# Gated cross-attention with context layer norm, written in raw Bass as one software pipeline over 128 head-chunk slots, with split float32r matmuls

A Trainium2 kernel in raw Bass, reviewed for correctness before it was run.

## The reference

~~~python
import numpy as np
import jax
import jax.numpy as jnp
def _softmax(x, axis=-1):
    return jax.nn.softmax(x, axis=axis)
def _gelu(x):
    return jax.nn.gelu(x, approximate=True)
def _silu(x):
    return jax.nn.silu(x)
def _sigmoid(x):
    return jax.nn.sigmoid(x)
def _layernorm(x, axis=-1, eps=1e-05):
    m = jnp.mean(x, axis=axis, keepdims=True)
    v = jnp.var(x, axis=axis, keepdims=True)
    return (x - m) / jnp.sqrt(v + eps)
def _scatter_add(tgt, idx, src, axis=0):
    return tgt.at[idx].add(src)
def _segment_sum(src, seg, n):
    return jax.ops.segment_sum(src, seg, n)
kernel_name = 'mk_xattn_seq_d1_seqx_r4_bc1146'
def setup_inputs(seed: int=0):
    np.random.seed(seed)
    _w = jnp.asarray
    def _rec_inputs():
        import jax
        import jax.numpy as jnp
        _rk = jax.random.key(seed)
        x = -0.0003929 + 0.9999 * jax.random.normal(jax.random.fold_in(_rk, 1), (32, 112, 512), jnp.float32)
        _lenS = 112 - jax.random.randint(jax.random.fold_in(_rk, 7), (32,), 0, max(1, 112 // 4) + 1, jnp.int32)
        _lenS2 = 375 - jax.random.randint(jax.random.fold_in(_rk, 8), (32,), 0, max(1, 375 // 4) + 1, jnp.int32)
        _ctx_2048P = jax.random.normal(jax.random.fold_in(_rk, 11), (32, 16, 512), jnp.float32)
        _ctx_2048c = jax.random.dirichlet(jax.random.fold_in(_rk, 511), 0.3 * jnp.ones((16,), jnp.float32), (32, 375))
        _ctx_2048t = jnp.einsum('bsk,bkd->bsd', _ctx_2048c, _ctx_2048P)
        _ctx_2048t = _ctx_2048t * jax.lax.rsqrt(jnp.mean(jnp.square(_ctx_2048t)) + 1e-12) * 0.953939
        ctx_2048 = -8.57375e-05 + 0.999917 * (_ctx_2048t + 0.3 * jax.random.normal(jax.random.fold_in(_rk, 611), (32, 375, 512), jnp.float32))
        _validS = jnp.arange(112)[None, :] < _lenS[:, None]
        _validS2 = jnp.arange(375)[None, :] < _lenS2[:, None]
        _causal = jnp.tril(jnp.ones((112, 112), dtype=bool))
        mask_BxS2_bf1 = jnp.ones((32, 375), dtype=bool)
        return (x, ctx_2048, mask_BxS2_bf1)
    x, ctx_2048, mask_BxS2_bf1 = _rec_inputs()
    def _L0_xattn_setup():
        import jax, jax.numpy as jnp
        import numpy as np
        HIDDEN = 512
        HEADS = 16
        HEAD_DIM = HIDDEN // HEADS
        LN_EPS = 1e-05
        GATE_INIT = 0.5
        def _layer_norm(x, gamma, beta):
            mu = jnp.mean(x, axis=-1, keepdims=True)
            var = jnp.mean(jnp.square(x - mu), axis=-1, keepdims=True)
            return (x - mu) * jax.lax.rsqrt(var + LN_EPS) * gamma + beta
        key = jax.random.key(seed)
        ks = jax.random.split(key, 8)
        B, T_TEXT, T_AUDIO = (4, 512, 375)
        s = 0.02
        return {'hidden_states': jax.random.normal(ks[0], (B, T_TEXT, HIDDEN), jnp.float32), 'audio_kv': jax.random.normal(ks[1], (B, T_AUDIO, HIDDEN), jnp.float32), 'audio_attention_mask': jnp.ones((B, T_AUDIO), dtype=bool), 'Wq': jax.random.normal(ks[2], (HIDDEN, HIDDEN), jnp.float32) * s, 'Wk': jax.random.normal(ks[3], (HIDDEN, HIDDEN), jnp.float32) * s, 'Wv': jax.random.normal(ks[4], (HIDDEN, HIDDEN), jnp.float32) * s, 'Wo': jax.random.normal(ks[5], (HIDDEN, HIDDEN), jnp.float32) * s, 'ln_gamma': jnp.ones((HIDDEN,), jnp.float32), 'ln_beta': jnp.zeros((HIDDEN,), jnp.float32), 'gate': jnp.array([GATE_INIT], jnp.float32)}
    _L0_xattn_all = _L0_xattn_setup()
    _L0_xattn_in = {k: v for k, v in _L0_xattn_all.items() if k in ('Wq', 'Wk', 'Wv', 'Wo', 'ln_gamma', 'ln_beta', 'gate')}
    del _L0_xattn_all
    return {'x': x, 'ctx_2048': ctx_2048, 'mask_BxS2_bf1': mask_BxS2_bf1, 'L0_xattn_Wq': _L0_xattn_in['Wq'], 'L0_xattn_Wk': _L0_xattn_in['Wk'], 'L0_xattn_Wv': _L0_xattn_in['Wv'], 'L0_xattn_Wo': _L0_xattn_in['Wo'], 'L0_xattn_ln_gamma': _L0_xattn_in['ln_gamma'], 'L0_xattn_ln_beta': _L0_xattn_in['ln_beta'], 'L0_xattn_gate': _L0_xattn_in['gate']}
def reference(x, ctx_2048, mask_BxS2_bf1, L0_xattn_Wq, L0_xattn_Wk, L0_xattn_Wv, L0_xattn_Wo, L0_xattn_ln_gamma, L0_xattn_ln_beta, L0_xattn_gate):
    import jax
    import jax.numpy as jnp
    def _L0_xattn_ref(hidden_states, audio_kv, audio_attention_mask, Wq, Wk, Wv, Wo, ln_gamma, ln_beta, gate):
        import jax, jax.numpy as jnp
        import numpy as np
        HIDDEN = 512
        HEADS = 16
        HEAD_DIM = HIDDEN // HEADS
        LN_EPS = 1e-05
        GATE_INIT = 0.5
        def _layer_norm(x, gamma, beta):
            mu = jnp.mean(x, axis=-1, keepdims=True)
            var = jnp.mean(jnp.square(x - mu), axis=-1, keepdims=True)
            return (x - mu) * jax.lax.rsqrt(var + LN_EPS) * gamma + beta
        B, Tt, D = hidden_states.shape
        Ta = audio_kv.shape[1]
        scale = HEAD_DIM ** (-0.5)
        a = _layer_norm(audio_kv, ln_gamma, ln_beta)
        Q = (hidden_states @ Wq.T).reshape(B, Tt, HEADS, HEAD_DIM).transpose(0, 2, 1, 3)
        K = (a @ Wk.T).reshape(B, Ta, HEADS, HEAD_DIM).transpose(0, 2, 1, 3)
        V = (a @ Wv.T).reshape(B, Ta, HEADS, HEAD_DIM).transpose(0, 2, 1, 3)
        scores = jnp.einsum('bhtd,bhsd->bhts', Q, K) * scale
        mask = audio_attention_mask[:, None, None, :]
        scores = jnp.where(mask, scores, jnp.float32(-jnp.inf))
        attn = jax.nn.softmax(scores, axis=-1)
        out = jnp.einsum('bhts,bhsd->bhtd', attn, V)
        out = out.transpose(0, 2, 1, 3).reshape(B, Tt, D)
        out = out @ Wo.T
        return hidden_states + jnp.tanh(gate) * out
    x = _L0_xattn_ref(x, ctx_2048, mask_BxS2_bf1, L0_xattn_Wq, L0_xattn_Wk, L0_xattn_Wv, L0_xattn_Wo, L0_xattn_ln_gamma, L0_xattn_ln_beta, L0_xattn_gate)
    return x
_drawn_inputs = setup_inputs
def setup_inputs(seed=0):
    import zlib
    import numpy as np
    out = dict(_drawn_inputs(seed))
    spreads = {'L0_xattn_ln_gamma': (1.0, 0.6), 'L0_xattn_ln_beta': (0.0, 0.8)}
    factors = {'L0_xattn_Wq': 8.0, 'L0_xattn_Wk': 8.0}
    for name, (base, spread) in spreads.items():
        noise = np.random.default_rng([zlib.crc32(name.encode()), seed]).standard_normal(out[name].shape)
        drawn = base * np.exp(spread * noise) if base else spread * noise
        out[name] = jnp.asarray(drawn.astype(out[name].dtype))
    for name, factor in factors.items():
        out[name] = (out[name] * factor).astype(out[name].dtype)
    return out
~~~

## The kernel

A first version; none has passed the check yet.

The kernel computes the whole layer on one core: Q for all batches first, then a five-engine pipeline. Each slot handles four heads of one batch, while the K, V, context-transpose and output work of neighbouring items is interleaved. Gamma is folded into the K and V weights, and beta becomes a per-feature bias. Precision comes from splitting operands into float32r high and low parts and running three matmul passes. All ordering is by hand-placed semaphores, whose counts are affine in the loop register.

~~~python
from contextlib import ExitStack
import concourse.bass as bass
from concourse import mybir
F32 = mybir.dt.float32
F32R = mybir.dt.float32r
U8 = mybir.dt.uint8
ALU = mybir.AluOpType
ACT = mybir.ActivationFunctionType
B, T, S, D = 32, 112, 375, 512
HEADS, HD = 16, 32
KT = D // 128
HC = 128 // HD
ST, SP_ = 3, 125
SE = S + 1
GB = 4
GROUPS = B // GB
GN = GB * T
SLOTS = B * KT
LOOP = 2 * KT
SCALE = float(HD) ** -0.5
EPS = 1e-5
LOWEST = -3.4e38
PASSES = ((0, 0), (0, 1), (1, 0))
def xattn(nc, xT, x, ctx, mask, wqT, wkT, wvT, woT, gamma, beta, gate, out):
    es = ExitStack()
    with es:
        def sb(name, shape, dt=F32):
            return es.enter_context(nc.sbuf_tensor(name, shape, dt))
        def sem(name):
            return es.enter_context(nc.semaphore(name))
        w_kvo = [sb(f"w_{w}", [128, 2, KT, D], F32R) for w in "kvo"]
        wk, wv, wo = w_kvo
        qT = sb("qT", [128, B, KT, T])
        flat = qT[:, :, :, :].rearrange("p b c t -> p (b c t)")
        WN = KT * D
        raw0 = B * KT * T - 4 * WN
        raw_k, raw_v, raw_o, raw_q = [
            flat[:, raw0 + i * WN:raw0 + (i + 1) * WN].rearrange("p (c n) -> p c n", c=KT)
            for i in (1, 2, 3, 0)]
        RAW_GROUP = raw0 // (KT * GN)
        shared_r = sb("shared_r", [128, 2 * WN + 4 * KT * GN], F32R)
        def cut_r(at, *shape):
            n = 1
            for k in shape:
                n *= k
            names = "abcd"[:len(shape)]
            ap = shared_r[:, at:at + n].rearrange(
                f"p ({' '.join(names)}) -> p {' '.join(names)}", **dict(zip(names, shape)))
            return at + n, ap
        at, wq = cut_r(0, 2, KT, D)
        at, xr = cut_r(at, 2, 2, KT, GN)
        at, cT = cut_r(0, 2, 2, KT, SE)
        at, kT = cut_r(at, 2, 2, SE)
        at, qr = cut_r(at, 2, 2, KT, T)
        at, oT = cut_r(at, 2, 2, KT, T)
        shared_f = sb("shared_f", [128, 2 * ST * D + 2 * HC * S + HC * ST * T])
        xraw = shared_f[:, 0:2 * KT * GN].rearrange("p (g c n) -> p g c n", g=2, c=KT)
        v_sb = shared_f[:, 0:2 * ST * D].rearrange("p (b j n) -> p b j n", b=2, j=ST)
        at = 2 * ST * D
        prob = shared_f[:, at:at + 2 * HC * S].rearrange("p (q h s) -> p q h s", q=2, h=HC)
        at += 2 * HC * S
        probT = shared_f[:, at:at + HC * ST * T].rearrange("p (i t) -> p i t", t=T)
        cn = sb("cn", [128, 2, ST, D])
        xy = sb("xy", [128, 2, D])
        mask_u8 = sb("mask_u8", [128, 2, S], U8)
        mask_b = sb("mask_b", [128, 2, S])
        ident = sb("ident", [128, 128])
        gam = sb("gam", [128, KT])
        bet = sb("bet", [128, KT])
        gat = sb("gat", [128, 1])
        bias_kv = sb("bias_kv", [128, 2, KT])
        stats = sb("stats", [128, ST, 6])
        mv = sb("mv", [128, 2, ST, 2])
        half = sb("half", [128, ST])
        vare = sb("vare", [128, ST])
        rs0 = sb("rs0", [128, ST])
        tmp = sb("tmp", [128, ST])
        rstd = sb("rstd", [128, ST])
        nmean = sb("nmean", [128, ST])
        top = sb("top", [128, 2, HC])
        ntop = sb("ntop", [128, 2, HC])
        den = sb("den", [128, 2, HC])
        rden = sb("rden", [128, 2, HC])
        bank = [es.enter_context(nc.psum_tensor(f"bank{i}", [128, 512], F32)) for i in range(8)]
        KPV, VO, PA, PX = 4, 5, 6, 7
        ld_const = sem("ld_const")
        ld_w = {w: sem(f"ld_w{w}") for w in "qkvo"}
        ld_xT = [sem(f"ld_xT{i}") for i in range(2)]
        ld_ctx = [sem(f"ld_ctx{i}") for i in range(2)]
        ld_x = [sem(f"ld_x{i}") for i in range(2)]
        ld_mask = [sem(f"ld_mask{i}") for i in range(2)]
        stored = [sem(f"stored{i}") for i in range(2)]
        ident_done = sem("ident_done")
        ident_step = sem("ident_step")
        pad_done = sem("pad_done")
        wq_hi = sem("wq_hi")
        wq_done = sem("wq_done")
        xr_hi = sem("xr_hi")
        xr_done = sem("xr_done")
        w_hi = sem("w_hi")
        w_done = sem("w_done")
        q_mm = sem("q_mm")
        q_out = sem("q_out")
        bias_mm = sem("bias_mm")
        bias_done = sem("bias_done")
        gate_done = sem("gate_done")
        bn_step = sem("bn_step")
        stats_done = sem("stats_done")
        ln_step = sem("ln_step")
        ln_done = sem("ln_done")
        qr_step = sem("qr_step")
        qr_done = sem("qr_done")
        mask_step = sem("mask_step")
        mask_done = sem("mask_done")
        c_mm = sem("c_mm")
        c_hi = sem("c_hi")
        c_done = sem("c_done")
        k_mm = sem("k_mm")
        k_hi = sem("k_hi")
        k_done = sem("k_done")
        v_mm = sem("v_mm")
        v_done = sem("v_done")
        s_mm = sem("s_mm")
        max_step = sem("max_step")
        max_done = sem("max_done")
        exp_done = sem("exp_done")
        rden_done = sem("rden_done")
        prob_done = sem("prob_done")
        t_mm = [sem(f"t_mm{i}") for i in range(3)]
        t_done = [sem(f"t_done{i}") for i in range(3)]
        pv_mm = sem("pv_mm")
        o_hi = sem("o_hi")
        o_done = sem("o_done")
        y_mm = sem("y_mm")
        y_done = sem("y_done")
        block = es.enter_context(nc.Block())
        xT_v = xT.rearrange("(c p) n -> p c n", p=128)
        ctx_v = ctx.rearrange("b (j p) d -> b p j d", p=SP_)
        wT = {"q": wqT, "k": wkT, "v": wvT, "o": woT}
        def live(i, k, shift, count):
            return not isinstance(i, int) or 0 <= k * i + shift < count
        def slots(engine, slot, first=-1, last=SLOTS // LOOP + 1):
            for i in range(first, 1):
                for r in range(LOOP):
                    slot(i, r)
            with engine.Fori(1, SLOTS // LOOP - 1) as i:
                for r in range(LOOP):
                    slot(i, r)
            for i in range(SLOTS // LOOP - 1, last):
                for r in range(LOOP):
                    slot(i, r)
        def v_item(r):
            b, u = r // KT, r % KT
            return {2: (b + 1, 0), 3: (b + 1, 1), 0: (b, 2), 1: (b, None)}[u]
        @block.sync
        def _(sync):
            def load_xT(i, g):
                sync.dma_start(xraw[:, g, :, :], xT_v[:, :, bass.ds(i * (2 * GN) + g * GN, GN)]) \
                    .then_inc(ld_xT[g], 16)
            def load_w(w, dst):
                sync.dma_start(dst, wT[w].rearrange("(c p) n -> p c n", p=128)).then_inc(ld_w[w], 16)
            def load_ctx(i, c):
                sync.dma_start(cn[0:SP_, c % 2, :, :], ctx_v[i * 2 + c, :, :, :]) \
                    .then_inc(ld_ctx[c % 2], 16)
            def load_mask(i, c):
                sync.dma_start(mask_u8[0:T, c % 2, :],
                               mask[bass.ds(i * 2 + c, 1), :].partition_broadcast(T)
                               .rearrange("p a s -> p (a s)")) \
                    .then_inc(ld_mask[c % 2], 16)
            def load_x(i, c):
                sync.dma_start(xy[0:T, c % 2, :], x[i * 2 + c, :, :]).then_inc(ld_x[c % 2], 16)
            load_w("q", raw_q)
            load_xT(0, 0)
            sync.dma_start(gam[:, :], gamma).then_inc(ld_const, 16)
            sync.dma_start(bet[:, :], beta).then_inc(ld_const, 16)
            sync.dma_start(gat[:, :], gate.partition_broadcast(128)).then_inc(ld_const, 16)
            load_xT(0, 1)
            load_w("k", raw_k)
            load_w("v", raw_v)
            load_w("o", raw_o)
            for b in (0, 1):
                load_ctx(0, b)
                load_mask(0, b)
                load_x(0, b)
            with sync.Fori(1, GROUPS // 2) as i:
                for g in range(2):
                    sync.wait_ge(xr_done, i * 2 + (g - 1))
                    load_xT(i, g)
            def slot(i, r):
                if r % KT:
                    return
                c = r // KT
                if live(i, 2, c + 2, B) and not (isinstance(i, int) and 2 * i + c + 2 < 2):
                    sync.wait_ge(c_mm, i * LOOP + (r + KT))
                    load_ctx(i, c + 2)
                if live(i, 2, c - 1, B):
                    sync.wait_ge(y_done, i * 2 + c)
                    sync.dma_start(out[i * 2 + (c - 1), :, :], xy[0:T, (c + 1) % 2, :]) \
                        .then_inc(stored[(c + 1) % 2], 16)
                    if live(i, 2, c + 1, B):
                        sync.wait_ge(stored[(c + 1) % 2], (i + c) * 16)
                        load_x(i, c + 1)
                if live(i, 2, c + 2, B) and not (isinstance(i, int) and 2 * i + c + 2 < 2):
                    sync.wait_ge(mask_done, i * 2 + (c + 1))
                    load_mask(i, c + 2)
            slots(sync, slot)
            sync.wait_ge(stored[0], 16 * (B // 2))
            sync.wait_ge(stored[1], 16 * (B // 2))
        @block.gpsimd
        def _(pool):
            pool.memset(ident[:, :], 0.0).then_inc(ident_step, 1)
            pool.memset(half[:, :], -0.5).then_inc(ident_step, 1)
            pool.wait_ge(ident_step, 2)
            pool.affine_select(out=ident[:, :], in_=ident[:, :], compare_op=ALU.not_equal, fill=1.0,
                               base=0, pattern=[[-1, 128]], channel_multiplier=1) \
                .then_inc(ident_done, 1)
            def split_q(i, c):
                src = qT[:, bass.ds(i * 2 + c, 1), :, :].rearrange("p a c t -> p (a c) t")
                if not (isinstance(i, int) and 2 * i + c < 2):
                    pool.wait_ge(s_mm, i * LOOP + (c - 1) * KT)
                pool.tensor_copy(qr[:, c % 2, 0, :, :], src).then_inc(qr_step, 1)
                pool.wait_ge(qr_step, i * 2 + (c + 1))
                pool.tensor_tensor(qr[:, c % 2, 1, :, :], src, qr[:, c % 2, 0, :, :].bitcast(F32),
                                   ALU.subtract).then_inc(qr_done, 1)
            def convert_mask(i, c):
                m = mask_b[0:T, c % 2, :]
                pool.wait_ge(ld_mask[c % 2], (i + c // 2 + 1) * 16)
                if not (isinstance(i, int) and 2 * i + c < 2):
                    pool.wait_ge(max_done, i * LOOP + (c - 1) * KT)
                pool.tensor_scalar(m, mask_u8[0:T, c % 2, :], -1.0, 3e38, ALU.add, ALU.mult) \
                    .then_inc(mask_step, 1)
                pool.wait_ge(mask_step, i * 2 + (c + 1))
                pool.tensor_scalar(m, m, 3e38, None, ALU.mult).then_inc(mask_done, 1)
            def normalise(i, c):
                STEPS = 8
                done = [i * (2 * STEPS) + c * STEPS]
                def then(ins):
                    ins.then_inc(ln_step, 1)
                    done[0] = done[0] + 1
                    pool.wait_ge(ln_step, done[0])
                P = SP_
                pool.wait_ge(stats_done, i * 2 + (c + 1))
                then(pool.tensor_scalar(nmean[:P, :], mv[:P, c % 2, :, 0], -1.0, None, ALU.mult))
                then(pool.tensor_scalar(vare[:P, :], mv[:P, c % 2, :, 1], EPS, None, ALU.add))
                then(pool.tensor_tensor(rs0[:P, :], vare[:P, :], half[:P, :], ALU.pow))
                then(pool.tensor_tensor(tmp[:P, :], vare[:P, :], rs0[:P, :], ALU.mult))
                then(pool.tensor_tensor(tmp[:P, :], tmp[:P, :], rs0[:P, :], ALU.mult))
                then(pool.tensor_scalar(tmp[:P, :], tmp[:P, :], -0.5, 1.5, ALU.mult, ALU.add))
                then(pool.tensor_tensor(rstd[:P, :], tmp[:P, :], rs0[:P, :], ALU.mult))
                for j in range(ST):
                    last = pool.tensor_scalar(cn[:P, c % 2, j, :], cn[:P, c % 2, j, :],
                                              nmean[:P, j:j + 1], rstd[:P, j:j + 1],
                                              ALU.add, ALU.mult)
                last.then_inc(ln_step, 1)
                done[0] = done[0] + 1
                pool.wait_ge(ln_step, done[0])
                pool.sem_inc(ln_done, 1)
            def slot(i, r):
                if r % KT:
                    return
                c = r // KT
                if live(i, 2, c + 1, B):
                    split_q(i, c + 1)
                    convert_mask(i, c + 1)
                if live(i, 2, c + 2, B):
                    normalise(i, c + 2)
            pool.wait_ge(q_out, GROUPS)
            pool.memset(cT[:, :, :, :, S:SE].rearrange("p a b c s -> p (a b c) s").bitcast(F32), 0.0) \
                .then_inc(pad_done, 1)
            slots(pool, slot)
        @block.scalar
        def _(act):
            act.wait_ge(ld_const, 48)
            act.activation(gat[:, :], gat[:, :], ACT.Tanh).then_inc(gate_done, 1)
            for w, raw, dst in (("k", raw_k, wk), ("v", raw_v, wv), ("o", raw_o, wo)):
                act.wait_ge(ld_w[w], 16)
                for k in range(KT):
                    scale = 1.0 if w == "o" else gam[:, k:k + 1]
                    act.activation(dst[:, 0, k, :], raw[:, k, :], ACT.Copy, scale=scale) \
                        .then_inc(w_hi, 1)
            def q_group(i, g):
                for m in range(KT):
                    act.wait_ge(q_mm, i * (2 * KT) + (g * KT + m + 1))
                    dst = qT[:, bass.ds(i * (2 * GB) + g * GB, GB), m, :]
                    last = act.activation(dst, bank[KT * g + m][:, 0:GN]
                                          .rearrange("p (b t) -> p b t", t=T), ACT.Copy)
                last.then_inc(q_out, 1)
            q_group(0, 0)
            q_group(0, 1)
            act.wait_ge(bias_mm, 1)
            act.activation(bias_kv[:, :, :].rearrange("p w m -> p (w m)"), bank[0][:, 0:2 * KT],
                           ACT.Copy).then_inc(bias_done, 1)
            act.wait_ge(wq_done, KT)
            act.wait_ge(w_done, 3 * KT)
            with act.Fori(1, GROUPS // 2) as i:
                for g in range(2):
                    q_group(i, g)
            def slot(i, r):
                if live(i, LOOP, r - 2, SLOTS):
                    p, u = (r - 2) // KT % 2, (r - 2) % KT
                    act.wait_ge(pv_mm, i * LOOP + (r - 1))
                    act.activation(oT[:, p, 0, u, :], bank[KPV][:, 0:T], ACT.Identity,
                                   bias=bias_kv[:, 1, u:u + 1]).then_inc(o_hi, 1)
                if live(i, LOOP, r + 5, SLOTS):
                    p, k = (r + 5) // KT % 2, (r + 5) % KT
                    act.wait_ge(c_mm, i * LOOP + (r + 6))
                    act.activation(cT[:, p, 0, k, 0:S], bank[PX][:, 0:S], ACT.Copy).then_inc(c_hi, 1)
                transposed(i, r, 0)
                if live(i, LOOP, r, SLOTS):
                    act.wait_ge(max_done, i * LOOP + (r + 1))
                    for h in range(HC):
                        last = act.activation(prob[0:T, r % 2, h, :], prob[0:T, r % 2, h, :], ACT.Exp,
                                              bias=ntop[0:T, r % 2, h:h + 1], scale=SCALE,
                                              accum_out=den[0:T, r % 2, h:h + 1])
                    last.then_inc(exp_done, 1)
                if live(i, LOOP, r + 1, SLOTS):
                    q, u = (r + 1) % 2, (r + 1) % KT
                    act.wait_ge(k_mm, i * LOOP + (r + 2))
                    act.activation(kT[:, q, 0, :], bank[KPV][:, 0:SE], ACT.Identity,
                                   bias=bias_kv[:, 0, u:u + 1]).then_inc(k_hi, 1)
                transposed(i, r, 2)
                c, j = v_item(r)
                if j is not None and live(i, 2, c, B):
                    act.wait_ge(v_mm, i * (2 * ST) + (c * ST + j + 1))
                    act.activation(v_sb[0:SP_, c % 2, j, :], bank[VO][0:SP_, :], ACT.Copy) \
                        .then_inc(v_done, 1)
            def transposed(i, r, g):
                if live(i, LOOP, r - 1, SLOTS):
                    act.wait_ge(t_mm[g], i * LOOP + r)
                    if not isinstance(i, int) or LOOP * i + r - 1 > 0:
                        act.wait_ge(pv_mm, i * LOOP + (r - 1))
                    act.activation(probT[0:SP_, HC * g:HC * g + HC, :].rearrange("p i t -> p (i t)"),
                                   bank[PA][0:SP_, 0:HC * T], ACT.Copy).then_inc(t_done[g], 1)
            slots(act, slot)
        @block.vector
        def _(dve):
            def split(src, hi, lo, s_hi, count, s_done):
                dve.tensor_copy(hi, src).then_inc(s_hi, 1)
                dve.wait_ge(s_hi, count)
                dve.tensor_tensor(lo, src, hi.bitcast(F32), ALU.subtract).then_inc(s_done, 1)
            dve.wait_ge(ld_w["q"], 16)
            for k in range(KT):
                split(raw_q[:, k, :], wq[:, 0, k, :], wq[:, 1, k, :], wq_hi, k + 1, wq_done)
            def x_group(i, g):
                dve.wait_ge(ld_xT[g], (i + 1) * 16)
                if not isinstance(i, int) or i > 0:
                    dve.wait_ge(q_mm, i * (2 * KT) + (g - 1) * KT)
                split(xraw[:, g, :, :], xr[:, g, 0, :, :], xr[:, g, 1, :, :],
                      xr_hi, i * 2 + (g + 1), xr_done)
            x_group(0, 0)
            x_group(0, 1)
            for n, (w, raw, dst) in enumerate((("k", raw_k, wk), ("v", raw_v, wv), ("o", raw_o, wo))):
                for k in range(KT):
                    dve.wait_ge(w_hi, n * KT + k + 1)
                    scale = 1.0 if w == "o" else gam[:, k:k + 1]
                    dve.scalar_tensor_tensor(dst[:, 1, k, :], raw[:, k, :], scale,
                                             dst[:, 0, k, :].bitcast(F32), ALU.mult, ALU.subtract) \
                        .then_inc(w_done, 1)
            with dve.Fori(1, GROUPS // 2) as i:
                for g in range(2):
                    x_group(i, g)
            def slot(i, r):
                if live(i, LOOP, r - 2, SLOTS):
                    p, u = (r - 2) // KT % 2, (r - 2) % KT
                    dve.wait_ge(o_hi, i * LOOP + (r - 1))
                    dve.scalar_tensor_tensor(oT[:, p, 1, u, :], bank[KPV][:, 0:T],
                                             bias_kv[:, 1, u:u + 1], oT[:, p, 0, u, :].bitcast(F32),
                                             ALU.add, ALU.subtract).then_inc(o_done, 1)
                if live(i, LOOP, r + 5, SLOTS):
                    p, k = (r + 5) // KT % 2, (r + 5) % KT
                    dve.wait_ge(c_hi, i * LOOP + (r + 6))
                    dve.tensor_tensor(cT[:, p, 1, k, 0:S], bank[PX][:, 0:S],
                                      cT[:, p, 0, k, 0:S].bitcast(F32), ALU.subtract) \
                        .then_inc(c_done, 1)
                if live(i, LOOP, r, SLOTS):
                    q, c = r % 2, r // KT
                    if r % KT == 0:
                        dve.wait_ge(mask_done, i * 2 + (c + 1))
                    dve.wait_ge(s_mm, i * LOOP + (r + 1))
                    if not isinstance(i, int) or LOOP * i + r >= 2:
                        dve.wait_ge(t_mm[2], i * LOOP + (r - 1))
                    for h in range(HC):
                        dve.tensor_tensor_reduce(
                            out=prob[0:T, q, h, :], in0=bank[h][0:T, 0:S], in1=mask_b[0:T, c, :],
                            scale=1.0, scalar=LOWEST, op0=ALU.add, op1=ALU.max,
                            accum_out=top[0:T, q, h:h + 1]).then_inc(max_step, 1)
                    dve.wait_ge(max_step, i * (LOOP * HC) + (r + 1) * HC)
                    dve.tensor_scalar(ntop[0:T, q, :], top[0:T, q, :], -SCALE, None, ALU.mult) \
                        .then_inc(max_done, 1)
                if live(i, LOOP, r - 1, SLOTS):
                    dve.wait_ge(t_mm[1], i * LOOP + r)
                    if not isinstance(i, int) or LOOP * i + r - 1 > 0:
                        dve.wait_ge(pv_mm, i * LOOP + (r - 1))
                    dve.tensor_copy(probT[0:SP_, HC:2 * HC, :].rearrange("p i t -> p (i t)"),
                                    bank[PX][0:SP_, 0:HC * T]).then_inc(t_done[1], 1)
                if live(i, LOOP, r + 1, SLOTS):
                    q, u = (r + 1) % 2, (r + 1) % KT
                    dve.wait_ge(k_hi, i * LOOP + (r + 2))
                    dve.scalar_tensor_tensor(kT[:, q, 1, :], bank[KPV][:, 0:SE],
                                             bias_kv[:, 0, u:u + 1], kT[:, q, 0, :].bitcast(F32),
                                             ALU.add, ALU.subtract).then_inc(k_done, 1)
                if live(i, LOOP, r, SLOTS):
                    q = r % 2
                    dve.wait_ge(exp_done, i * LOOP + (r + 1))
                    dve.reciprocal(rden[0:T, q, :], den[0:T, q, :]).then_inc(rden_done, 1)
                    dve.wait_ge(rden_done, i * LOOP + (r + 1))
                    for h in range(HC):
                        last = dve.tensor_scalar(prob[0:T, q, h, :], prob[0:T, q, h, :],
                                                 rden[0:T, q, h:h + 1], None, ALU.mult)
                    last.then_inc(prob_done, 1)
                if r % KT == 0 and live(i, 2, r // KT + 2, B):
                    c = r // KT + 2
                    dve.wait_ge(ld_ctx[c % 2], (i + c // 2 + 1) * 16)
                    if not (isinstance(i, int) and 2 * i + c < 2):
                        dve.wait_ge(ln_done, i * 2 + (c - 1))
                    for j in range(ST):
                        dve.bn_stats(stats[0:SP_, j, :], cn[0:SP_, c % 2, j, :]).then_inc(bn_step, 1)
                    dve.wait_ge(bn_step, i * (2 * ST) + (c + 1) * ST)
                    for j in range(ST):
                        last = dve.bn_aggr(mv[0:SP_, c % 2, j, :], stats[0:SP_, j, :])
                    last.then_inc(stats_done, 1)
                if r % KT == 1 and live(i, 2, r // KT - 1, B):
                    c = r // KT - 1
                    if r == 1:
                        dve.wait_ge(ld_x[1], i * 16)
                    else:
                        dve.wait_ge(ld_x[0], (i + 1) * 16)
                    dve.wait_ge(gate_done, 1)
                    dve.wait_ge(y_mm, i * 2 + (c + 1))
                    dve.scalar_tensor_tensor(xy[0:T, c % 2, :], bank[VO][0:T, :], gat[0:T, 0:1],
                                             xy[0:T, c % 2, :], ALU.mult, ALU.add) \
                        .then_inc(y_done, 1)
            slots(dve, slot)
        @block.tensor
        def _(pe):
            def product(dst, pairs, s_done=None):
                for k, (l, m) in enumerate(pairs):
                    last = pe.matmul(dst, l, m, start=(k == 0), stop=(k == len(pairs) - 1))
                return last
            def q_group(i, g):
                pe.wait_ge(xr_done, i * 2 + (g + 1))
                if not isinstance(i, int) or i > 0:
                    pe.wait_ge(q_out, i * 2 + (g - 1))
                for m in range(KT):
                    product(bank[KT * g + m][:, 0:GN],
                            [(wq[:, a, k, 128 * m:128 * m + 128], xr[:, g, c, k, :])
                             for k in range(KT) for a, c in PASSES]).then_inc(q_mm, 1)
            pe.wait_ge(wq_done, KT)
            q_group(0, 0)
            q_group(0, 1)
            pe.wait_ge(ld_w["k"], 16)
            pe.wait_ge(ld_w["v"], 16)
            pe.wait_ge(ld_const, 48)
            pe.wait_ge(q_out, 1)
            for w, raw in enumerate((raw_k, raw_v)):
                for m in range(KT):
                    last = product(bank[0][:, KT * w + m:KT * w + m + 1],
                                   [(raw[:, k, 128 * m:128 * m + 128], bet[:, k:k + 1])
                                    for k in range(KT)])
            last.then_inc(bias_mm, 1)
            pe.wait_ge(bias_done, 1)
            with pe.Fori(1, GROUPS // 2) as i:
                for g in range(2):
                    q_group(i, g)
            def transpose_probs(i, r, g):
                for e in range(HC):
                    h, j = divmod(HC * g + e, ST)
                    last = pe.transpose(bank[PX if g == 1 else PA][0:SP_, e * T:(e + 1) * T],
                                        prob[0:T, (r - 1) % 2, h, SP_ * j:SP_ * j + SP_],
                                        ident[0:T, 0:T])
                last.then_inc(t_mm[g], 1)
            def slot(i, r):
                here = live(i, LOOP, r, SLOTS)
                before = live(i, LOOP, r - 1, SLOTS)
                if here:
                    c, u, q = r // KT, r % KT, r % 2
                    if u == 0:
                        pe.wait_ge(qr_done, i * 2 + (c + 1))
                    pe.wait_ge(k_done, i * LOOP + (r + 1))
                    if not isinstance(i, int) or LOOP * i + r > 0:
                        pe.wait_ge(max_done, i * LOOP + r)
                    for k, (a, d) in enumerate(PASSES):
                        for h in range(HC):
                            rows = slice(HD * h, HD * h + HD)
                            last = pe.matmul(bank[h][0:T, 0:SE], qr[rows, c, a, u, :], kT[rows, q, d, :],
                                             start=(k == 0), stop=(k == len(PASSES) - 1))
                    last.then_inc(s_mm, 1)
                if before:
                    pe.wait_ge(prob_done, i * LOOP + r)
                    if not isinstance(i, int) or LOOP * i + r - 1 > 0:
                        pe.wait_ge(t_done[2], i * LOOP + (r - 1))
                    transpose_probs(i, r, 0)
                    pe.wait_ge(c_done, i * LOOP + (r + 6) if live(i, LOOP, r + 5, SLOTS) else SLOTS)
                    if not live(i, LOOP, r + 5, SLOTS):
                        pe.wait_ge(t_done[1], i * LOOP + (r - 1))
                    transpose_probs(i, r, 1)
                if live(i, LOOP, r + 1, SLOTS):
                    c, u, q = (r + 1) // KT, (r + 1) % KT, (r + 1) % 2
                    if u == 0:
                        pe.wait_ge(c_done, i * LOOP + (c + 1) * KT)
                        pe.wait_ge(pad_done, 1)
                        pe.wait_ge(w_done, 3 * KT)
                    if live(i, LOOP, r - 2, SLOTS):
                        pe.wait_ge(o_done, i * LOOP + (r - 1))
                    elif not isinstance(i, int) or LOOP * i + r >= 0:
                        pe.wait_ge(k_done, i * LOOP + (r + 1))
                    product(bank[KPV][:, 0:SE],
                            [(wk[:, a, k, 128 * u:128 * u + 128], cT[:, c % 2, d, k, :])
                             for k in range(KT) for a, d in PASSES]).then_inc(k_mm, 1)
                if before:
                    pe.wait_ge(t_done[0], i * LOOP + r)
                    transpose_probs(i, r, 2)
                c, j = v_item(r)
                if j is not None and live(i, 2, c, B):
                    pe.wait_ge(c_done, i * LOOP + (c + 1) * KT)
                    if not (isinstance(i, int) and 2 * i + c == 0 and j == 0):
                        pe.wait_ge(v_done, i * (2 * ST) + (c * ST + j))
                    if j == 0 and (not isinstance(i, int) or 2 * i + c >= 2):
                        pe.wait_ge(y_done, i * 2 + (c - 1))
                    product(bank[VO][0:SP_, :],
                            [(cT[:, c % 2, d, k, SP_ * j:SP_ * j + SP_], wv[:, a, k, :])
                             for k in range(KT) for a, d in PASSES]).then_inc(v_mm, 1)
                if r % KT == 1 and live(i, 2, r // KT - 1, B):
                    c = r // KT - 1
                    pe.wait_ge(o_done, i * LOOP + (c + 1) * KT)
                    if live(i, 2, c + 1, B):
                        pe.wait_ge(v_done, i * (2 * ST) + (c + 2) * ST)
                    else:
                        pe.wait_ge(y_done, i * 2 + c)
                    product(bank[VO][0:T, :],
                            [(oT[:, c % 2, a, k, :], wo[:, d, k, :])
                             for k in range(KT) for a, d in PASSES]).then_inc(y_mm, 1)
                if before:
                    c, u = (r - 1) // KT, (r - 1) % KT
                    for g in range(3):
                        pe.wait_ge(t_done[g], i * LOOP + r)
                    if u == 0:
                        pe.wait_ge(v_done, i * (2 * ST) + (c + 1) * ST)
                    if live(i, LOOP, r + 1, SLOTS):
                        pe.wait_ge(k_done, i * LOOP + (r + 2))
                    else:
                        pe.wait_ge(k_done, SLOTS)
                        pe.wait_ge(o_done, i * LOOP + (r - 1))
                    for j in range(ST):
                        for h in range(HC):
                            col = HD * (HC * u + h)
                            last = pe.matmul(bank[KPV][HD * h:HD * h + HD, 0:T],
                                             v_sb[0:SP_, c % 2, j, col:col + HD],
                                             probT[0:SP_, ST * h + j, :],
                                             start=(j == 0), stop=(j == ST - 1))
                    last.then_inc(pv_mm, 1)
                if live(i, LOOP, r + 6, SLOTS):
                    c, k = (r + 6) // KT, (r + 6) % KT
                    pe.wait_ge(ln_done, i * 2 + (c + 1))
                    if before:
                        pe.wait_ge(t_done[1], i * LOOP + r)
                    elif not isinstance(i, int) or LOOP * i + r + 6 > 0:
                        pe.wait_ge(c_done, i * LOOP + (r + 6))
                    for j in range(ST):
                        last = pe.transpose(bank[PX][:, SP_ * j:SP_ * j + SP_],
                                            cn[0:SP_, c % 2, j, 128 * k:128 * k + 128],
                                            ident[0:SP_, 0:SP_])
                    last.then_inc(c_mm, 1)
            pe.wait_ge(ident_done, 1)
            pe.wait_ge(q_out, GROUPS)
            slots(pe, slot)
def kernel(x, ctx_2048, mask_BxS2_bf1, L0_xattn_Wq, L0_xattn_Wk, L0_xattn_Wv, L0_xattn_Wo,
           L0_xattn_ln_gamma, L0_xattn_ln_beta, L0_xattn_gate):
    import numpy as np
    import concourse.bacc as bacc
    from concourse.bass_utils import run_bass_kernel_spmd
    x = np.ascontiguousarray(x)
    arrays = {
        "in_xT": np.ascontiguousarray(x.reshape(B * T, D).T),
        "in_x": x,
        "in_ctx": np.ascontiguousarray(ctx_2048),
        "in_mask": np.ascontiguousarray(mask_BxS2_bf1).view(np.uint8),
        "in_wqT": np.ascontiguousarray(np.asarray(L0_xattn_Wq).T),
        "in_wkT": np.ascontiguousarray(np.asarray(L0_xattn_Wk).T),
        "in_wvT": np.ascontiguousarray(np.asarray(L0_xattn_Wv).T),
        "in_woT": np.ascontiguousarray(np.asarray(L0_xattn_Wo).T),
        "in_gamma": np.ascontiguousarray(np.asarray(L0_xattn_ln_gamma).reshape(KT, 128).T),
        "in_beta": np.ascontiguousarray(np.asarray(L0_xattn_ln_beta).reshape(KT, 128).T),
        "in_gate": np.ascontiguousarray(L0_xattn_gate),
    }
    nc = bacc.Bacc("TRN2", target_bir_lowering=False, num_devices=1)
    args = [nc.dram_tensor(n, a.shape, mybir.dt.from_np(a.dtype), kind="ExternalInput").ap()
            for n, a in arrays.items()]
    out = nc.dram_tensor("out", (B, T, D), F32, kind="ExternalOutput").ap()
    xattn(nc, *args, out)
    return run_bass_kernel_spmd(nc, [arrays], core_ids=[0]).results[0]["out"]
~~~

## The check

The check is the build for the chip, then a run in the instruction-level simulator with its race detector on. The run must end, and the outputs must be finite and agree with the reference within bounds. The ways it can end:

A. it passes
B. a data race: two accesses to the same memory (SBUF, PSUM or DRAM) that nothing orders, a PSUM bank conflict among them
C. a semaphore race: a wait that different increments can meet, or an increment or clear that is not ordered with a wait and can change what the wait sees
D. deadlock or hang: instructions wait on each other for ever, whether the build finds the cycle, the simulator stops, or the run times out
E. NaN or inf turns up in an output or on the way
F. wrong values: finite, but they differ from the reference by more than the check allows
G. a read of memory that was never written or still holds another tile's data, or an access out of bounds
H. the build refuses the kernel: no space, an operand or instruction that the hardware rules do not allow, or a check of the builder such as low-precision accumulation
I. the chip stops the program with an error

## The review, before the run

Write n = 8i+r for the slot number; static trips cover n = -8..7 and 120..135, and the dynamic loop covers 8..119.

**KPV bank (K product and PV).** In slot n, PE writes K item n+1, then PV item n-1.
- The K product waits `o_done >= n-1`, so PV item n-2 is drained. For n = 0 and 1 it waits `k_done >= n+1` instead.
- PV waits `k_done >= n+2`, so both ACT and DVE have left the bank.
- In the tail (n = 127, 128) the waits become `k_done >= 128` and `o_done >= n-1`. Closed.
- The four open PV groups lie in separate quadrants, so each `start=(j == 0)` clears only its own bits.

**PX bank.** The order is context item n+5, prob transposes g=1, context item n+6. The waits `c_done >= n+6` and `t_done[1] >= n` separate them. From n = 123 the alternative wait `t_done[1] >= n-1` takes over. Closed.

**PA and VO.** In PA, g=0 waits `t_done[2] >= n-1` and g=2 waits `t_done[0] >= n`. In VO, V for batch b runs in slots 4b-2, 4b-1 and 4b, and y for batch b-2 in slot 4b-3. `y_done >= b-1`, `v_done >= 3b+j` and `v_done >= 3(batch+2)` cover the handovers between these, except that the last y waits `y_done >= 31` instead.

**Score banks 0–3.** `max_done >= n` precedes item n. Each row tile has its own bank.

**SBUF reuse.**
- `prob[q]`: DVE waits `t_mm[2] >= n-1`, so item n-2 is fully transposed.
- `probT`: all three copies wait `pv_mm >= n-1`.
- `kT`, `cT`, `oT`, `v_sb`: the PE increment that releases the writer follows the last PE reader in program order. For example, context item 4b comes after K item 4b-5 in slot 4b-6.
- `qr` and `mask_b` wait `s_mm` and `max_done >= 4(b-1)`. `mv` waits `ln_done >= b-1`.
- `xy`: store, wait `stored >= (i+c)*16`, reload. The counts match for both parities.

**Overlaid regions.** Group 3 of Q (elements 5376..7168) is the first to reach raw weights at 6144. ACT waits `wq_done`, `w_done` and `bias_mm` before group 2. `shared_r` changes use after all Q products, through `q_mm` or `q_out`; its second layout ends at 11104 of 11264. V starts at slot -2 without a direct `w_done` wait, but PE's `q_out >= GROUPS` implies ACT's `w_done >= 12`.

**Same-engine dependences.** `max_step`, `bn_step`, `rden_done`, `qr_step`, `mask_step` and `ln_step` guard reads of fresh results. ACT's read of `bias_kv` follows `q_mm >= 9`, which follows `bias_done`.

**Deadlock.** Within a slot the chain runs o/c drain, max, exp, K split, normalise. Sync round b needs y of batch b-1 (slot 4b+1) before loading mask b+2, which Pool needs only in round b+1. Context b+2 needs round b-1 finished, that is y at slot 4b-3. No cycle found, and the first and last trips balance.

**DMA semaphores.** Every reuse follows a full wait on the previous transfer. `ld_const` is waited at its total of 48.

**Space and reads.** About 202 KB per partition, under the roughly 208 KiB usable (the Trainium skill, "SBUF — State Buffer"). Pad column 375 of `cT` is zeroed before the K product. All read rows and columns are written.

**Numerics.** Dropping only low×low leaves near-fp32 scores, which the 8× weights need. The max is subtracted; the all-ones mask gives 0, never inf. `pow` is refined by a Newton step. The V bias after PV is valid because rows are normalised first.

**Least trusted place.** The builder's rules for float32r: row-tiled scores, 125-column stationary operands starting at odd offsets, and the pad written through `bitcast(F32)`. Moving counts are all even, and PV, which needs column tiles, is plain fp32. The Trainium skill page "PSUM — Partial Sum Buffer" says float32r matmuls force the full column group, and every such output here starts at partition 0. No line of the code closes the rest.

Chances: A 66%, B 8%, C 3%, D 4%, E 1%, F 5%, G 2%, H 10%, I 1%.

Forecast: A

## The result

The version passed the check.

## Why

The version passed, so the build accepted every instruction, the race detector found no unordered pair, and the outputs agreed with the reference. No earlier try and no run with a part left out is shown. The orderings below are read from the code, and each slip named is not run. Write n = 8i + r.

**Loop bounds.** `live` returns true for every register value, so the dynamic loop must contain only trips where everything is live. `engine.Fori(1, SLOTS // LOOP - 1)` runs i = 1 to 14. At i = 14 the furthest batch is 2·14 + 1 + 2 = 31 and the furthest context item is 8·14 + 7 + 6 = 125. At i = 1 the earliest item is 6. One more dynamic trip would have loaded batches 32 and 33, out of bounds.

**Bank `KPV`.** PE writes K item n+1 and then PV item n−1 in one slot. The first waits `pe.wait_ge(o_done, i * LOOP + (r - 1))`, the second `pe.wait_ge(k_done, i * LOOP + (r + 2))`. Both semaphores are incremented by DVE, which reads after ACT through `o_hi` and `k_hi`, so one wait covers both readers. Waiting on `k_hi` instead would have let PV write while DVE still read.

**`cT`, two batches deep.** K item 4b+3, the last reader of batch b, is issued in slot 4b+2. The transposes of item 4b+8, whose copy overwrites that half, come later in the same slot. ACT copies only after `act.wait_ge(c_mm, i * LOOP + (r + 6))`. ACT has also passed `act.wait_ge(k_mm, i * LOOP + (r + 2))` in slot 4b+2, a count reached when K item 4b+3 finishes, so this half is guarded twice.

**Order on the sync queue.** In round b, `load_ctx(i, c + 2)` is issued before `sync.wait_ge(y_done, i * 2 + c)`. In slot 4b DVE waits for that load. The `y_done` value that sync then waits for comes from DVE's slot 4b+1. With the load after the wait, DVE would wait for sync and sync for DVE, a deadlock.

**Overlaid storage.** Q group 3 covers elements 5376 to 7168 of `qT` and first reaches the raw weights at 6144. ACT passes `bias_mm`, `wq_done` and `act.wait_ge(w_done, 3 * KT)` before group 2. In `shared_f`, `xraw` (0 to 3584) lies under `v_sb` and the start of `prob` (from 3072). Its last reader is the DVE split for group 7; PE needs that `xr_done`, then ACT's `q_out`, before its own slots begin, and `v_sb` and `prob` are first written after products of those slots. In `shared_r`, the pad `memset` and the `qr` split come after GpSimd's own wait for `q_out` at 8, and the writers of `cT`, `kT` and `oT` follow PE's wait for the same value.

**Semaphore counts.** `stored[1]` is waited at 16i after batches 1, 3, … 2i−1, which are i stores. `stored[0]` is waited at 16(i+1) after batches 0 to 2i. `normalise` makes 7 + 1 increments, matching `STEPS = 8`.

**Open accumulation groups.** The four score row tiles go to `bank[h]`, one bank each. The four PV groups use `bank[KPV][HD * h:HD * h + HD, 0:T]`, one quadrant each. `start` therefore clears only its own group's bits, as the Trainium skill page "PSUM — Partial Sum Buffer" describes.

**Numerics.** Each float32r operand is a high part plus the residual of that part, and `PASSES` drops only low times low. Beta enters as a bias from the raw weights, gamma through the scaled ones, which is the reference's algebra.

The evidence does not settle how close the error is to its bound, nor whether all three passes are needed. The mask is all ones, so the masked branch, which would add minus infinity, is not run.

## On a chip

The simulator pass leaves open the accuracy on a chip of `ALU.pow` on GpSimd and of float32r rounding, about which nothing is shown. For `ACT.Exp`, the Trainium skill page "ScalarE: Activation LUTs" gives a measured error of up to 165 ULP for inputs in [1,2) and 187 ULP computed from the tables over [-10,10], and the distance to the check's bound is not shown.

## The review in hindsight

The forecast was right. What decided it was following each shared bank across slots with the item number, for example "PV waits `k_done >= n+2`, so both ACT and DVE have left the bank", together with the raw-weight overlay worked out at 5376 to 7168 against 6144. The deadlock paragraph also picked the right pair of places, the y product and the next loads.

There is one real gap. Under "Overlaid regions" the review treats the raw weights in `qT` and the two layouts of `shared_r`, but never `shared_f`, where `xraw` ends at 3584 and `prob` begins at 3072. The overlap is safe, because PE's slots lie behind `q_out` at 8 and so behind the last read of `xraw`, and `v_sb` and `prob` are first written after products of those slots, but the review did not close it.

"The first and last trips balance" also stands without numbers. The bounds to give for the dynamic loop are item 6 at i = 1, and batch 31 and item 125 at i = 14.

The place it trusted least, the builder's rules for float32r, was left open honestly. The build accepted it.

## What to carry to other kernels

In a hand-synchronised pipeline whose guards are dropped inside a register loop, work out the furthest look-ahead and look-back at the first and last dynamic trip, and check that both stay in range. For each bank or buffer that is used again, name the last reader on each engine and check that the count waited for is reached only after that reader has finished, through its own increment or one ordered after it. On a queue that both loads and stores, check that a load needed early does not stand behind a wait that is met only later. List every overlay of storage, with element ranges, before calling reuse safe.
